# A change to a kernel

A Trainium2 kernel in raw Bass. Each change is traced through the code before it is run; then its result is given, and at the end why.

## The inputs

The reference program's inputs, by name, type and shape:

~~~text
x: float32 [100000, 96]
src: int32 [50000]
dst: int32 [50000]
edge_attr_96: float32 [50000, 96]
L0_gnn_W0: float32 [96, 96]
L0_gnn_b0: float32 [96]
L0_gnn_g0: float32 [96]
L0_gnn_be0: float32 [96]
L0_gnn_W1: float32 [96, 96]
L0_gnn_b1: float32 [96]
L0_gnn_g1: float32 [96]
L0_gnn_be1: float32 [96]
L1_gnn_W1: float32 [96, 96]
L1_gnn_b1: float32 [96]
L1_gnn_W2: float32 [96, 96]
L1_gnn_b2: float32 [96]
~~~

## The kernel

This version passes the check below. Parts that the changes do not touch are left out, as marked.

~~~python
import math
from collections import deque
from contextlib import ExitStack
import concourse.bass as bass
from concourse import mybir
class Item:
    def __init__(self, at, per, c, total):
        self.at, self.per, self.c, self.total = at, per, c, total
        self.index = c if at is None else at * per + c
    def of(self, ring, passes=0):
        slot = self.c % ring
        n = self.c // ring + passes * len(range(slot, self.total, ring))
# ... lines 13 to 17 left out
def run_steps(eng, per_turn, stages):
# ... lines 19 to 37 left out
    while t < end:
# ... lines 39 to 41 left out
        if stretch >= 3 and t > 0:
            with eng.Fori(t, t + stretch) as at:
# ... lines 44 to 154 left out
def gnn_kernel(nc, x, src, dst, edge_attr, w0, b0, g0, be0, w1, b1, g1, be1, mw1, mb1, mw2, mb2, out):
# ... lines 156 to 161 left out
    N, D = x.shape
    E = src.shape[0]
    P, S = 128, 8
    BLOCK = P * S
    BLOCKS = -(-N // BLOCK)
# ... lines 167 to 173 left out
    WIDE = D + 1
# ... lines 175 to 185 left out
    X_RING, Y_RING, HOTS, QUADS, ATTRS, ROWS_P = 10, 10, 6, 12, 5, 3
# ... lines 187 to 207 left out
    table0, table1, table2 = (nc.dram_tensor(n, (PADDED, w), fp32, kind="Internal").ap()
# ... lines 209 to 215 left out
        return v.rearrange("(a d) -> a d", a=1)
    def block_parts(it):
        return TAIL_P if it.last() else P
    def edge_parts(it):
        return TAIL_E if it.last() else P
    def groups(lag, stage):
        return (lag, stage, 4, GROUPS, 0, GROUPS)
    def behind(r, lead):
        z = lead + 4
        def at_step(d, k):
            return max(0, k - z - d)
        def blocks(d, stage, lo=0, hi=BLOCKS):
            return [(z + d, stage, 4, BLOCKS, lo, hi)]
        def halves(d, stage):
            return [(2 * z + d, stage, 8, 2 * BLOCKS, 0, 2 * BLOCKS)]
        return blocks, halves, at_step
    def first_blocks(lag, stage):
        return (lag, stage, 8, BLOCKS, 0, BLOCKS)
    def half(it):
        h, n = it.of(2)
        return it.c // 2 % 2, h, n
    def four_back(it):
        return it.at is not None or it.c >= 4
    ctx, held = ExitStack(), []
    with ctx:
        held.append(ctx)
        def sb(name, shape, dt=fp32):
            return held[-1].enter_context(nc.sbuf_tensor(name, shape, dt))
        def sbs(name, n, shape, dt=fp32):
            return [sb(f"{name}{i}_", shape, dt) for i in range(n)]
        def sem(name):
            return held[-1].enter_context(nc.semaphore(name))
        def sems(name, n):
            return [sem(f"{name}{i}") for i in range(n)]
        in_band = sb("in_band", [1, 1], i32)
        ps = [ctx.enter_context(nc.psum_tensor(f"ps{i}", [P, 2, 512], fp32)) for i in range(4)]
        ps_turn, ps_sum, ps_out = ps[0], ps[1], (ps[2], ps[3])
        lin_in, fast_weights, dst_in, src_in = sem("lin_in"), sem("fast_weights"), sem("dst_in"), sem("src_in")
        pool_set, pe_part, counted, deg_summed = sem("pool_set"), sem("pe_part"), sem("counted"), sem("deg_summed")
# ... lines 255 to 262 stand in the diff
        TURNED_EDGES, DEG_COUNTED, RANKED, TURNED_W1, TURNED_DST, TURNED_SRC, FITS_SUMMED = range(1, 8)
        fast = ExitStack()
        with fast:
            held.append(fast)
            ident_f = sb("ident_f", [P, P])
            node_at = sb("node_at", [P, S, P])
            w0a_f, mw2a_f = sb("w0a_f", [D + 1, D]), sb("mw2a_f", [D + 1, D])
            w1a_f, w1s_f = sb("w1a_f", [D + 3, D]), sb("w1s_f", [D, D])
            turn_w1 = sb("turn_w1", [D, 2])
            g0c_f, mw1s_f, mb1s_f = sb("g0c_f", [D, 1]), sb("mw1s_f", [D, D]), sb("mb1s_f", [D, 1])
            gain1_f, shift1_f = sb("gain1_f", [P, D]), sb("shift1_f", [P, D])
            dst_of, src_of = sb("dst_of", [P, SLOTS]), sb("src_of", [P, SLOTS], i32)
            ds2 = sb("ds2", [P, COLS, 2])
            starts = sb("starts", [1, SUPERS], i32)
            x_f = sbs("x_f", X_RING, [P, S, D])
            stat_a, stat_b = sbs("stat_a", 2, [P, COLS4, 3]), sbs("stat_b", 2, [P, COLS4, 3])
            scale_a, shift_a, var_a, rstd_a, var_c = (
                sbs(n, 2, [P, COLS4]) for n in ("scale_a", "shift_a", "var_a", "rstd_a", "var_c"))
            square_f, gap_f = (sb(n, [P, COLS4]) for n in ("square_f", "gap_f"))
            power_f = sbs("power_f", 3, [P, COLS4], i32)
            y_f = sbs("y_f", Y_RING, [P, S, D])
            rows_f = sbs("rows_f", 3, [P, 4 * S * (D + 3)])
            early = ExitStack()
            with early:
                held.append(early)
                ones = sb("ones", [P, P])
                edge_rows, edge_rowsf = sb("edge_rows", [P, 4, P], i32), sb("edge_rowsf", [P, 4, P])
                base_node = sb("base_node", [P, TILES])
                e_part, e_high, e_low, e_rel = (
                    sb(n, [P, TILES], i32) for n in ("e_part", "e_high", "e_low", "e_rel"))
                part_h, col_h = sb("part_h", [P, TILES], fp16), sb("col_h", [P, TILES], fp16)
                count_p, count_c = sb("count_p", [P, P, CHUNK], fp16), sb("count_c", [P, HOT_COLS, CHUNK], fp16)
                hot_p = sbs("hot_p", 2, [P, CHUNK * P], fp16)
                hot_c = sbs("hot_c", 2, [P, CHUNK * HOT_COLS], fp16)
                zeros_b = sb("zeros_b", [P, HALF], fp16)
                deg_f, root_f, recip_f, sq_f = (sb(n, [P, COLS]) for n in ("deg_f", "root_f", "recip_f", "sq_f"))
                cuts, counts = sb("cuts", [P, SUPERS]), sb("counts", [P, SUPERS])
                signs, deg_copy = sbs("signs", 2, [P, 4 * P]), sb("deg_copy", [P, COLS])
                bound, rank_f = sb("bound", [1, SUPERS]), sb("rank_f", [1, SUPERS])
# ... lines 302 to 313 left out
            x0_f = x_f + y_f
# ... lines 315 to 318 left out
            self_done, summed_f, skip_done, messages, out_done, quad_split, high_done = (
                sem(n) for n in ("self_done", "summed_f", "skip_done", "messages", "out_done",
                                 "quad_split", "high_done"))
            kept = sems("kept", X_RING)
            x_shifted, gained_f = sem("x_shifted"), sem("gained_f")
            pair_done, hot_ready_f, evicted, projected, tanh_done, normed_f = (
                sem(n) for n in ("pair_done", "hot_ready_f", "evicted", "projected", "tanh_done", "normed_f"))
            h_done, edges_relu, hide_mm, hidden_done, hidden_ones, out_mm = (
                sem(n) for n in ("h_done", "edges_relu", "hide_mm", "hidden_done", "hidden_ones", "out_mm"))
            held.pop()
        general = ExitStack()
        with general:
# ... lines 331 to 359 left out
            before = sb("before", [P, U, GROUP], bf16)
# ... lines 361 to 368 left out
            got = sbs("got", 4, [P, U, WIDE])
            attr = sbs("attr", 2, [P, U, D])
            message = sbs("message", 2, [P, U, D])
            summed = sbs("summed", 2, [P, U, WIDE])
            x_in = sbs("x_in", 4, [P, S, D])
            a_in = sbs("a_in", 2, [P, S * WIDE])
            scaled = sbs("scaled", 2, [P, S * WIDE])
            turned = sbs("turned", 2, [D + 2, BLOCK])
            hidden = sbs("hidden", 2, [D + 1, BLOCK])
            tanhs = sbs("tanhs", 4, [P, S, D])
            normed = sbs("normed", 2, [P, S, D])
            gained = sbs("gained", 2, [P, S, D])
            shifted = sbs("shifted", 2, [P, S, D])
            x1 = sbs("x1", 4, [P, S, D])
            x_ring = x_in + x1
            h_out = sbs("h_out", 4, [P, S * WIDE])
            x_plus_h = sbs("x_plus_h", 2, [P, S, D])
            stats = sbs("stats", 4, [P, S, 6])
            mean2, mdiff, m2sum, mdiff2, var, rstd, ln_a, ln_b = (
                sbs(n, 4, [P, S]) for n in ("mean2", "mdiff", "m2sum", "mdiff2", "var", "rstd", "ln_a", "ln_b"))
            stats_b = sbs("stats_b", 4, [P, S, 6])
            mean2_b, mdiff_b, m2sum_b, mdiff2_b, var_b, rstd_b, ln_b_b = (
                sbs(n + "_b", 4, [P, S]) for n in ("mean2", "mdiff", "m2sum", "mdiff2", "var", "rstd", "ln_b"))
            edges_in, EDGES_IN_0 = lin_in, 16 * 3
            weights_in, WEIGHTS_IN_0 = fast_weights, 16 * 12
            spare_zeroed, SPARE_ZEROED_0 = dst_in, 16 * SUPERS
            consts_ready, CONSTS_READY_0 = deg_summed, 1
            fill, FILL_0 = counted, SUPERS
            ones_ready, ONES_READY_0 = root_known, 2
            index_ready, INDEX_READY_0 = chunk_ready, len(CHUNKS)
            index_step, INDEX_STEP_0 = applied, BLOCKS
            tail_clear, TAIL_CLEAR_0 = chunk_used, len(CHUNKS)
            w1_ready, W1_READY_0 = src_in, 16 * SUPERS
            be0_w1, BE0_W1_0 = pe_part, FITS_SUMMED
            hot_ready = sems("hot_ready", 2)
            hot_part_ready = sems("hot_part_ready", 2)
            part_taken = sems("part_taken", 2)
            hot_used = sems("hot_used", 2)
            deg_ready, DEG_READY_0 = pool_set, SET_BANDS
# ... lines 408 to 415 stand in the diff
            d_ab = sem("d_ab")
            c_tanh, c_var, c_rstd, c_ab, c_applied, c_column, c_stored = (
                sems(n, 4) for n in ("c_tanh", "c_var", "c_rstd", "c_ab", "c_applied", "c_column", "c_stored"))
            p0_x = sems("p0_x", 8)
            d_shifted, d_gained, d_summed, d_skip, d_skip_stored = (
                sems(n, 2) for n in ("d_shifted", "d_gained", "d_summed", "d_skip", "d_skip_stored"))
            d_x, d_var, d_rstd, d_relu = (sems(n, 4) for n in ("d_x", "d_var", "d_rstd", "d_relu"))
            m_stored = sems("m_stored", 4)
            m_turned, m_evicted, m_mm1, m_hidden, m_mm2, m_out = (
                sems(n, 2) for n in ("m_turned", "m_evicted", "m_mm1", "m_hidden", "m_mm2", "m_out"))
            e_row, e_same, e_rows, e_step, e_mm, e_summed, e_added, e_attr, e_sum, e_msg = (
                sems(n, 2) for n in ("e_row", "e_same", "e_rows", "e_step", "e_mm", "e_summed", "e_added", "e_attr",
                                     "e_sum", "e_msg"))
            e_src, e_got = sems("e_src", 4), sems("e_got", 4)
            held.pop()
        def all_done(eng, ring_sems, total, passes, value):
            for j, s in enumerate(ring_sems):
                eng.wait_ge(s, value * passes * len(range(j, total, len(ring_sems))))
        def block_cols(i):
            return slice(i * S, (i + 1) * S)
        def slabs(t, w):
            return t[:, 0:S * w].rearrange("p (s d) -> p s d", s=S)
        def row_slabs(i, w):
            k = i % 4 * S * w
            return rows_f[i // 4 % 3][:, k:k + S * w].rearrange("p (s d) -> p s d", s=S)
        def batch_rows(n, w):
            return rows_f[n % 3][:, 0:4 * S * w].rearrange("p (c d) -> p c d", d=w)
        def batch_cols(n):
            return min(4, BLOCKS - 4 * n) * S
        def ends_batch(i):
            return i % 4 == 3 or i == BLOCKS - 1
        def stored_before(stage, n):
            blocks = sum(min(4, BLOCKS - 4 * m) for m in range(n % 3, BATCHES, 3))
            return 16 * (stage * blocks + sum(min(4, BLOCKS - 4 * m) for m in range(n % 3, n, 3)))
        def table_written(eng, stage):
            for j in range(3):
                eng.wait_ge(stored[j], stored_before(stage + 1, j))
        def parts_at(i):
            return TAIL_P if plan.at[i] == BLOCKS - 1 else P
# ... lines 455 to 457 left out
        def hot_free(eng, turn):
            if turn >= HOTS:
                b_layer, b_h = divmod(turn - HOTS, HOT_N)
                eng.wait_ge(pair_done, b_layer * PAIRS + plan.hot_last[b_h] + 1)
# ... lines 462 to 465 left out
            slot, n = quad_slot(layer, q)
            return 16 * sum(plan.quads[k % QUAD_N][3] for k in range(slot, n + 1, QUADS))
        def high_slot(layer, q):
            n = layer * QUAD_N + q
            return n % HIGHS, n
        def high_free(eng, turn):
            if turn >= HIGHS:
                b_layer, b_q = divmod(turn - HIGHS, QUAD_N)
                eng.wait_ge(pair_done, b_layer * PAIRS + plan.last_pair[b_q] + 1)
        def hot_view(slot, pw):
            return hot[slot][:, 0:S * pw].rearrange("e (s p) -> e s p", p=pw)
        def prologue_sync(sp):
            sp.dma_start(edge_rows[:, 0:3, :], dst[0:WHOLE * P].rearrange("(g p e) -> p g e", p=P, e=P)).then_inc(lin_in, 16)
            sp.wait_ge(dve_part, TAIL_CLEARED)
            sp.dma_start(edge_rows[0:FULL - WHOLE, 3, :], dst[WHOLE * P:FULL * P].rearrange("(p e) -> p e", e=P)
                         ).then_inc(lin_in, 16)
            sp.dma_start(edge_rows[FULL - WHOLE:FULL - WHOLE + 1, 3, 0:E - FULL * P], row(dst[FULL * P:E])
                         ).then_inc(lin_in, 16)
            for tile, w, b in ((w0a_f, w0, b0), (mw2a_f, mw2, mb2)):
                sp.dma_start(tile[0:D, :], w).then_inc(fast_weights, 16)
                sp.dma_start(tile[D:D + 1, :], row(b)).then_inc(fast_weights, 16)
            sp.dma_start(w1s_f[:, :], w1).then_inc(fast_weights, 16)
            sp.dma_start(w1a_f[D + 2:D + 3, :], row(b1)).then_inc(fast_weights, 16)
            sp.dma_start(mw1s_f[:, :], mw1).then_inc(fast_weights, 16)
            for tile, v in ((mb1s_f, mb1), (g0c_f, g0)):
                sp.dma_start(tile[:, :], v.rearrange("(d a) -> d a", a=1)).then_inc(fast_weights, 16)
            sp.dma_start(turn_w1[:, 1:2], be0.rearrange("(d a) -> d a", a=1)).then_inc(fast_weights, 16)
            for tile, v in ((gain1_f, g1), (shift1_f, be1)):
                sp.dma_start(tile[:, :], row(v).to_broadcast([P, D])).then_inc(fast_weights, 16)
            ring0 = len(x0_f)
            for i in range(BLOCKS + ring0):
                if i >= ring0:
                    k = i - ring0
                    if k == 0:
                        sp.wait_ge(dve_part, STARTS)
                    if k < SUPERS:
                        t_n, slot = plan.tiles_of[k], plan.slot_of[k]
                        r = sp.value_load(starts[0:1, k:k + 1], min_val=0, max_val=E - P * t_n)
                        for to, v, landed in ((dst_rows, dst, dst_in), (src_rows, src, src_in)):
# ... lines 505 to 510 stand in the diff
                if i < BLOCKS:
                    parts = parts_at(i)
                    sp.dma_start(x0_f[i % ring0][0:parts, :, :].rearrange("p s d -> p (s d)"),
                                 rows(x, plan.at[i], parts)).then_inc(x0_in[i // 4 % len(x0_in)], 16)
        def fast_sync(sp):
            for layer in range(2):
                table_written(sp, layer)
                w = (D + 1, D + 3)[layer]
                table, to, to_w = ((table0, table1, D + 3), (table1, table2, D + 2))[layer]
                lag = (9, 14)[layer]
                def load_in(i):
                    if i >= 4:
                        sp.wait_ge(self_done, layer * BLOCKS + i - 3)
                    sp.dma_start(in_f[i % 4][:, 0:S * w], rows(table, plan.at[i])).then_inc(in_ready[i % 4], 16)
                def load_x(i):
                    k = i % X_RING
                    if i >= X_RING:
                        if layer == 0:
                            sp.wait_ge(kept[k], 16 * (i // X_RING))
                        else:
                            sp.wait_ge(summed_f, i - X_RING + 1)
                    parts = parts_at(i)
                    sp.dma_start(x_f[k][0:parts, :, :].rearrange("p s d -> p (s d)"),
                                 rows((x, skip)[layer], plan.at[i], parts)).then_inc(x_in_f[k], 16)
                def keep_x(i):
                    k = i % X_RING
                    parts = parts_at(i)
                    sp.wait_ge(x_shifted, i + 1)
                    sp.dma_start(rows(skip, plan.at[i], parts),
                                 x_f[k][0:parts, :, :].rearrange("p s d -> p (s d)")).then_inc(kept[k], 16)
                if layer == 1:
                    for k in range(X_RING):
                        sp.wait_ge(kept[k], 16 * len(range(k, BLOCKS, X_RING)))
                for i in range(-3, BLOCKS + lag):
                    if i + 3 < BLOCKS:
                        load_in(i + 3)
                    j = i + (2, 1)[layer]
                    if 0 <= j < BLOCKS:
                        load_x(j)
# ... lines 550 to 552 left out
                    if k >= 0:
                        if layer == 0:
                            sp.wait_ge(applied, BLOCKS + k + 1)
                        sp.wait_ge(cols_done, (layer + 1) * BATCHES + k // 4 + 1)
                        sp.dma_start(rows(to, plan.at[k]), row_slabs(k, to_w).rearrange("p s d -> p (s d)")
                                     ).then_inc(stored[k // 4 % 3], 16)
# ... lines 559 to 582 left out
                                 y_f[k % Y_RING][0:parts, :, :].rearrange("p s d -> p (s d)")
                                 ).then_inc(out_stored[k % Y_RING], 16)
            for j in range(Y_RING):
                sp.wait_ge(out_stored[j], 16 * len(range(j, BLOCKS, Y_RING)))
        def prologue_pool(pool):
            pool.memset(ones[:, :], 1.0).then_inc(pool_set, 1)
            pool.memset(ident_f[:, :], 0.0).then_inc(pool_set, 1)
            pool.wait_ge(pool_set, SET_FILL)
            pool.affine_select(out=ident_f[:, :], in_=ident_f[:, :], compare_op=ALU.not_equal, fill=1.0,
                               base=0, pattern=[[-1, P]], channel_multiplier=1).then_inc(pool_set, 1)
            t = 0
            while t < TILES:
                lo, first = plan.spans[t][0], t
                while t < TILES and plan.spans[t][0] == lo:
                    t += 1
                last = pool.memset(base_node[:, first:t], float(lo * BLOCK))
            last.then_inc(pool_set, 1)
            pool.memset(zeros_b[:, :], 0.0)
            pool.iota(count_p[:, :, :], [[1, P], [0, CHUNK]], base=0, channel_multiplier=0,
                      allow_small_or_imprecise_dtypes=True)
            pool.iota(count_c[:, :, :], [[1, HOT_COLS], [0, CHUNK]], base=0, channel_multiplier=0,
                      allow_small_or_imprecise_dtypes=True).then_inc(pool_set, 1)
            for i, (t_n, (b, _)) in enumerate(zip(plan.tiles_of, plan.supers)):
                pool.memset(cuts[:, i:i + 1], 0.5 - b * BLOCK)
                last = pool.memset(bound[:, i:i + 1], float(E - P * t_n))
            last.then_inc(pool_set, 1)
            pool.iota(node_at[:, :, :], [[1, S], [S, P]], base=0, channel_multiplier=0,
                      allow_small_or_imprecise_dtypes=True)
            pool.memset(band_lo[:, :], 0.0)
            pool.memset(band_hi[:, :], 0.0).then_inc(pool_set, 1)
            pool.wait_ge(pool_set, SET_EMPTY)
            bands = sorted(plan.bands.items())
            first = len(bands) // 2
            def set_bands(some):
                for slot, (lo, hi) in some:
                    pool.memset(band_lo[:, slot:slot + 1], float(lo))
                    last = pool.memset(band_hi[:, slot:slot + 1], float(hi))
                if some[-1] == bands[-1]:
                    last.then_inc(pool_set, 1)
# ... lines 622 to 630 stand in the diff
                w = (D + 1, D + 3, D + 2)[layer]
                table = (table0, table1, table2)[layer]
                for q, (_, slot, _, n) in enumerate(plan.quads):
                    g, turn = quad_slot(layer, q)
                    if turn >= QUADS:
                        b_layer, b_q = divmod(turn - QUADS, QUAD_N)
                        pool.wait_ge(pair_done, b_layer * PAIRS + plan.last_pair[b_q] + 1)
                    for u in range(n):
                        pool.indirect_dma_start(
                            out=got_f[g][:, u * w:(u + 1) * w], out_offset=None, in_=table[:, :],
                            in_offset=bass.IndirectOffsetOnAxis(ap=src_of[:, slot + u:slot + u + 1], axis=0)
                        ).then_inc(quad_in[g], 16)
        def spread(eng, i):
            k, j = i % len(x0_f), i // 4 % 2
            eng.wait_ge(scales_done, i // 4 + 1)
            for s in range(ROWS_P):
# ... lines 647 to 653 stand in the diff
            def tick():
                if waiting and next(waiting[0], None) is None:
                    waiting.popleft()
            def rest():
                while waiting:
                    tick()
            def inverse_root(st, at, var_t, to, c):
                dve.wait_ge(v_step, at)
                dve.tensor_scalar(var_t[:, 0:c], st[:, 0:c, 2], 1.0 / D, EPS, ALU.mult, ALU.add).then_inc(v_step, 1)
                at = step.up()
                yield True
                dve.wait_ge(v_step, at)
                dve.tensor_scalar(power_f[0][:, 0:c], var_t[:, 0:c].bitcast(i32), -0.5, float(ROOT_GUESS), ALU.mult,
                                  ALU.add).then_inc(v_step, 1)
                at = step.up()
                for k in range(3):
                    y = power_f[k][:, 0:c].bitcast(fp32)
                    end = to if k == 2 else power_f[k + 1][:, 0:c].bitcast(fp32)
                    yield True
                    dve.wait_ge(v_step, at)
                    dve.tensor_tensor(square_f[:, 0:c], y, y, ALU.mult).then_inc(v_step, 1)
                    at = step.up()
                    yield True
                    dve.wait_ge(v_step, at)
                    dve.scalar_tensor_tensor(out=gap_f[:, 0:c], in0=square_f[:, 0:c], scalar=-0.5, in1=var_t[:, 0:c],
                                             op0=ALU.mult, op1=ALU.mult).then_inc(v_step, 1)
                    at = step.up()
                    yield True
                    dve.wait_ge(v_step, at)
                    dve.scalar_tensor_tensor(out=end, in0=gap_f[:, 0:c], scalar=1.5, in1=y, op0=ALU.add, op1=ALU.mult
                                             ).then_inc(v_step, 1)
                    at = step.up()
                yield True
                dve.wait_ge(v_step, at)
            def batch_free(stage, n):
                if stored_before(stage, n):
                    dve.wait_ge(stored[n % 3], stored_before(stage, n))
            mean_read = {}
            def moments(st, i, tile):
                if i % 4 == 0 and id(st) in mean_read:
                    dve.wait_ge(*mean_read[id(st)])
                for s in range(0, S, 2):
                    c = i % 4 * S + s
                    last = dve.bn_stats(st[:, c:c + 2, :].rearrange("p c k -> p (c k)"),
                                        tile[:, s:s + 2, :].rearrange("p c d -> p d c"))
                    if s < S - 2:
                        tick()
                if ends_batch(i):
                    last.then_inc(v_step, 1)
                    return step.up()
                return None
            def small0(n, at):
                c, j = batch_cols(n), n % 2
# ... lines 707 to 712 stand in the diff
                yield True
                dve.wait_ge(v_step, at)
                dve.scalar_tensor_tensor(out=shift_a[j][:, 0:c], in0=stat_a[j][:, 0:c, 1], scalar=-1.0,
                                         in1=scale_a[j][:, 0:c], op0=ALU.mult, op1=ALU.mult).then_inc(scales_done, 1)
                mean_read[id(stat_a[j])] = scales_done, n + 1
                yield True
                batch_free(0, n)
                dve.tensor_copy(batch_rows(n, D + 1)[:, 0:c, D], ds2[:, cols, 1]).then_inc(cols_done, 1)
            def degrees():
                dve.memset(edge_rows[:, 3, :], -1).then_inc(dve_part, 1)
                dve.memset(dst_rows[:, :, :], -1)
                dve.memset(src_rows[:, :, :], 0).then_inc(dve_part, 1)
                dve.wait_ge(lin_in, 16 * 3)
                dve.tensor_copy(edge_rowsf[:, :, :], edge_rows[:, :, :]).then_inc(dve_part, 1)
                dve.wait_ge(pool_set, SET_BASES)
                dve.wait_ge(pe_part, TURNED_EDGES)
                dve.tensor_tensor(e_rel[:, :], ps[1][:, 0, 0:TILES], base_node[:, :], ALU.subtract).then_inc(v_step, 1)
                dve.wait_ge(v_step, step.up())
                dve.tensor_scalar(e_part[:, :], e_rel[:, :], 3, P - 1, ALU.arith_shift_right, ALU.bitwise_and)
                dve.tensor_scalar(e_high[:, :], e_rel[:, :], 10, 3, ALU.arith_shift_right, ALU.logical_shift_left)
                dve.tensor_scalar(e_low[:, :], e_rel[:, :], S - 1, None, ALU.bitwise_and).then_inc(v_step, 1)
                dve.wait_ge(v_step, step.up())
                dve.tensor_copy(part_h[:, :], e_part[:, :])
                dve.tensor_tensor(col_h[:, :], e_high[:, :], e_low[:, :], ALU.add).then_inc(v_step, 1)
                dve.wait_ge(v_step, step.up())
                dve.wait_ge(pool_set, SET_COUNTS)
                for m, (t, n, c) in enumerate(CHUNKS):
                    if m >= 2:
                        dve.wait_ge(chunk_used, m - 1)
                    dve.tensor_tensor(hot_p[m % 2][:, 0:P * n].rearrange("e (p t) -> e p t", t=n), count_p[:, :, 0:n],
                                      part_h[:, t:t + n].unsqueeze(1).to_broadcast([P, P, n]), ALU.is_equal)
                    dve.tensor_tensor(hot_c[m % 2][:, 0:c * n].rearrange("e (c t) -> e c t", t=n), count_c[:, 0:c, 0:n],
                                      col_h[:, t:t + n].unsqueeze(1).to_broadcast([P, c, n]), ALU.is_equal
                                      ).then_inc(chunk_ready, 1)
                dve.wait_ge(pe_part, DEG_COUNTED)
                for i, b, n in plan.runs:
                    h, c = divmod(b * S, HALF)
                    last = dve.tensor_scalar(deg_f[:, i * S:(i + n) * S], ps[0][:, h, c:c + n * S], 1.0, None, ALU.add)
                    if i + n in (16, BLOCKS):
# ... lines 752 to 804 left out
            def first_pass():
                for i in range(BLOCKS):
                    k, n = i % len(x0_f), i // 4
                    dve.wait_ge(x0_in[n % len(x0_in)], 16 * (n // len(x0_in) * 4 + len(range(4 * n, min(4 * n + 4, BLOCKS)))))
                    at = moments(stat_a[n % 2], i, x0_f[k])
# ... lines 810 to 816 left out
            def layers():
# ... lines 818 to 837 left out
                def one_hots(layer, i):
                    for m in plan.pairs_at[i]:
                        h, begun = plan.hot_of[m]
                        if begun:
# ... lines 842 to 852 left out
                def small1(layer, n, at):
                    c, j = batch_cols(n), n % 2
                    cols = slice(4 * n * S, 4 * n * S + c)
                    if n >= 2:
                        if layer == 0:
                            dve.wait_ge(applied, BLOCKS + 4 * n - 4)
                        else:
                            dve.wait_ge(normed_f, 4 * n - 4)
                    else:
                        dve.wait_ge(applied, (layer + 1) * BLOCKS)
                    yield from inverse_root(stat_a[j], at, var_a[j], rstd_a[j][:, 0:c], c)
                    if layer == 1:
                        dve.scalar_tensor_tensor(out=shift_a[j][:, 0:c], in0=stat_a[j][:, 0:c, 1], scalar=-1.0,
                                                 in1=rstd_a[j][:, 0:c], op0=ALU.mult, op1=ALU.mult).then_inc(scales_done, 1)
                        mean_read[id(stat_a[j])] = scales_done, 2 * BATCHES + n + 1
                        return
                    dve.tensor_tensor(scale_a[j][:, 0:c], rstd_a[j][:, 0:c], ds2[:, cols, 0], ALU.mult
                                      ).then_inc(scales_done, 1)
                    yield True
                    batch_free(1, n)
                    dve.wait_ge(scales_done, (layer + 1) * BATCHES + n + 1)
                    dve.scalar_tensor_tensor(out=batch_rows(n, D + 3)[:, 0:c, D], in0=stat_a[j][:, 0:c, 1], scalar=1.0,
                                             in1=scale_a[j][:, 0:c], op0=ALU.mult, op1=ALU.mult).then_inc(v_step, 1)
                    mean_read[id(stat_a[j])] = v_step, step.up()
                    yield True
                    dve.tensor_copy(batch_rows(n, D + 3)[:, 0:c, D + 1:D + 3], ds2[:, cols, :]).then_inc(cols_done, 1)
                def small2(n, at):
# ... lines 880 to 882 left out
                    dve.scalar_tensor_tensor(out=rows_n[:, 0:c, D], in0=stat_b[j][:, 0:c, 1], scalar=-1.0,
                                             in1=rows_n[:, 0:c, D + 1], op0=ALU.mult, op1=ALU.mult).then_inc(cols_done, 1)
                    mean_read[id(stat_b[j])] = cols_done, 2 * BATCHES + n + 1
                def shift_x(i):
                    k = i % X_RING
                    dve.wait_ge(x_in_f[k], 16 * (i // X_RING + 1))
                    if i < X_RING:
                        dve.wait_ge(applied, BLOCKS)
# ... lines 891 to 893 left out
                for layer in range(2):
                    one_hots(layer, 0)
                    for i in range(BLOCKS + (3 if layer == 0 else 9)):
# ... lines 897 to 909 left out
                        if layer == 1 and 0 <= k < BLOCKS:
# ... lines 911 to 915 left out
                            j, to = k % X_RING, row_slabs(k, D + 2)
# ... lines 917 to 920 left out
                            dve.tensor_tensor(to[:, :, 0:D], y_f[k % Y_RING][:, :, :], x_f[j][:, :, :], ALU.add
# ... lines 922 to 924 left out
                            at = moments(stat_b[k // 4 % 2], k, to[:, :, 0:D])
# ... lines 926 to 947 left out
                    dve.wait_ge(skip_done, i + 1)
                    dve.scalar_tensor_tensor(out=o, in0=ps[3][:, :, 0:HS], scalar=0.0, in1=o, op0=ALU.max, op1=ALU.add
                                             ).then_inc(out_done, 1)
                table_written(dve, 2)
                for t in hid_f:
                    last = dve.memset(t[D:D + 1, :], 1.0)
                last.then_inc(hidden_ones, 1)
                take_messages(0)
                one_hots(2, 0)
                for i in range(BLOCKS + 3):
                    if i >= 3:
                        finish(i - 3)
                    if i + 1 < BLOCKS:
                        take_messages(i + 1)
                        one_hots(2, i + 1)
                    if i < BLOCKS:
                        skip(i)
            return degrees, first_pass, layers
        def prologue_scalar(act):
            act.wait_ge(lin_in, 16 * 3)
            act.wait_ge(pool_set, SET_RANKS)
            for i in range(SUPERS):
                if i >= 2:
                    act.wait_ge(counted, i - 1)
                act.activation(signs[i % 2][:, :], edge_rows[:, :, :].rearrange("p g e -> p (g e)"), ACT.Sign,
                               bias=cuts[:, i:i + 1], accum_out=counts[:, i:i + 1]).then_inc(counted, 1)
            act.wait_ge(dve_part, DEG_FIRST)
            act.activation(root_f[:, 0:FIRST_COLS], deg_f[:, 0:FIRST_COLS], ACT.Sqrt).then_inc(root_known, 1)
            act.wait_ge(dve_part, DEG_ALL)
            act.activation(root_f[:, FIRST_COLS:COLS], deg_f[:, FIRST_COLS:COLS], ACT.Sqrt).then_inc(root_known, 1)
            act.activation(deg_copy[:, :], deg_f[:, :], ACT.Identity, accum_out=deg_sum[:, :]).then_inc(deg_summed, 1)
            def batch_free(stage, n):
                if stored_before(stage, n):
                    act.wait_ge(stored[n % 3], stored_before(stage, n))
            for i in range(BLOCKS):
                k, n = i % len(x0_f), i // 4
                to = row_slabs(i, D + 1)
                act.wait_ge(scales_done, n + 1)
                if i % 4 == 0:
# ... lines 987 to 996 stand in the diff
                    act.wait_ge(stored[n % 3], stored_before(stage, n))
            def evict(layer, i):
                w = (D + 1, D + 3, D)[layer]
                done = layer * BLOCKS + i
                act.wait_ge(pair_done, layer * PAIRS + plan.pairs_at[i][-1] + 1)
                if layer < 2 and i >= 2:
                    act.wait_ge(projected, layer * BLOCKS + i - 1)
                if layer == 2 and i >= 2:
                    act.wait_ge(hide_mm, 2 * (i - 1))
                act.copy(z_f[i % 2][0:w, :].rearrange("p (h c) -> p h c", h=2), ps[done % 2][0:w, :, :]
                         ).then_inc(evicted, 1)
            def tanh(layer, i):
                act.wait_ge(projected, layer * BLOCKS + i + 1)
                if i >= Y_RING:
                    if layer == 0:
                        act.wait_ge(applied, BLOCKS + i - Y_RING + 1)
                    else:
                        act.wait_ge(summed_f, i - Y_RING + 1)
                for s in range(S):
                    k = s % 4 * D
                    last = act.activation(y_f[i % Y_RING][:, s, :], ps[2 + i % 2][:, s // 4, k:k + D], ACT.Tanh,
                                          scale=ds2[:, i * S + s, 0:1])
                last.then_inc(tanh_done, 1)
            def scale_rows(i):
                n = i // 4
                to, y = row_slabs(i, D + 3), y_f[i % Y_RING]
                act.wait_ge(scales_done, BATCHES + n + 1)
                if i % 4 == 0:
                    batch_free(1, n)
                for s in range(S):
                    c = i % 4 * S + s
                    last = act.activation(to[:, s, 0:D], y[:, s, :], ACT.Copy, scale=scale_a[n % 2][:, c:c + 1])
                last.then_inc(applied, 1)
            def normalize(i):
                n = i // 4
                y = y_f[i % Y_RING]
                act.wait_ge(scales_done, 2 * BATCHES + n + 1)
                for s in range(S):
                    c = i % 4 * S + s
                    last = act.activation(y[:, s, :], y[:, s, :], ACT.Identity, bias=shift_a[n % 2][:, c:c + 1],
                                          scale=rstd_a[n % 2][:, c:c + 1])
# ... lines 1038 to 1058 left out
            def edge_relu(i):
                for q in plan.quads_at[i]:
# ... lines 1061 to 1063 left out
                    for u in range(n):
                        k = u * (D + 2)
                        last = act.activation(got_f[g][:, k:k + D], got_f[g][:, k:k + D], ACT.Relu,
                                              bias=got_f[g][:, k + D:k + D + 1], scale=got_f[g][:, k + D + 1:k + D + 2])
                    last.then_inc(edges_relu, 1)
            def relu_own(i):
# ... lines 1070 to 1075 left out
                for s in range(S):
                    last = act.activation(x_f[i % X_RING][:, s, :], own[:, s, 0:D], ACT.Relu, bias=own[:, s, D:D + 1],
                                          scale=own[:, s, D + 1:D + 2])
                last.then_inc(h_done, 1)
            def hide(i):
                for h in range(2):
# ... lines 1082 to 1084 left out
                    act.activation(hid_f[i % 2][0:D, h * HB:(h + 1) * HB], ps[2][0:D, h, :], ACT.Relu,
                                   bias=mb1s_f[:, :]).then_inc(hidden_done, 1)
# ... lines 1087 to 1136 left out
        def fast_tensor(pe):
# ... lines 1138 to 1172 left out
            def project(layer, i):
                w = (D + 1, D + 3)[layer]
                to = ps[2 + i % 2]
# ... lines 1176 to 1180 left out
                for s in range(S):
                    last = pe.matmul(to[:, s // 4, s % 4 * D:(s % 4 + 1) * D], z_f[i % 2][0:w, s * P:(s + 1) * P],
# ... lines 1183 to 1218 left out
        def general_sync(sp):
# ... lines 1220 to 1249 left out
            def store0(it):
                j, n = it.of(4)
                sp.wait_ge(c_applied[j], n + 1)
                sp.sem_inc(sp_begun, 1)
# ... lines 1254 to 1256 left out
            def one_round(r, lead):
# ... lines 1258 to 1274 left out
                def group_added(it):
# ... lines 1276 to 1278 left out
                    sp.sem_inc(sp_begun, 1)
# ... lines 1280 to 1311 left out
                def store(it):
# ... lines 1313 to 1315 left out
                    else:
                        sp.wait_ge(c_applied[q], it.of(4, r + 1)[1] + 1)
                        sp.sem_inc(sp_begun, 1)
# ... lines 1319 to 1354 left out
        def shift_x(eng):
            def stage(it):
                j, n = it.of(2)
                q, m = it.of(4)
                eng.wait_ge(d_x[q], 16 * (m + 1))
                eng.wait_ge(d_summed[j], n)
                eng.tensor_tensor(shifted[j][:, :, :], x_in[q][:, :, :],
# ... lines 1362 to 1364 left out
        def add_skip(eng):
            def stage(it):
                j, n = it.of(2)
                q, m = it.of(4)
                eng.wait_ge(d_relu[q], m + 1)
                eng.wait_ge(d_skip_stored[j], 16 * n)
                eng.tensor_tensor(x_plus_h[j][:, :, :], x1[q][:, :, :], wide(h_out[q], D), ALU.add
                                  ).then_inc(d_skip[j], 1)
            return stage
        def evict(eng, copy, r):
            def stage(it):
                j, n = it.of(2, r)
                eng.wait_ge(c_turned[j], n + 1)
                eng.wait_ge(c_mm[j], n)
# ... lines 1379 to 1382 left out
        def general_pool(pool):
# ... lines 1384 to 1393 left out
            def hot_parts(it):
# ... lines 1395 to 1397 left out
                pool.sem_inc(begun, 1)
# ... lines 1399 to 1414 left out
            def one_round(r, lead):
# ... lines 1416 to 1418 left out
                def scatter(it):
# ... lines 1420 to 1423 left out
                    pool.sem_inc(begun, 1)
# ... lines 1425 to 1431 left out
                def gather(it):
                    j, n = it.of(4, r)
                    pool.wait_ge(e_src[j], n + 1)
                    pool.sem_inc(begun, 1)
# ... lines 1436 to 1452 left out
        def general_vector(dve):
# ... lines 1454 to 1545 left out
            def copy_scaled(to, of):
                return dve.tensor_scalar(to, of, 1.0, None, ALU.mult)
            def one_round(r, lead):
# ... lines 1549 to 1600 left out
                def scale(it):
# ... lines 1602 to 1671 left out
                if r == 0:
                    stages += blocks(0, scale) + blocks(6, scales1)
                    stages += blocks(6, column) + blocks(4, stats1)
                    stages += blocks(1, evict(dve, copy_scaled, r), at_step(1, GROUPS))
                elif r == 1:
                    early = at_step(0, GROUPS)
                    stages += blocks(0, scale) + blocks(6, scales1) + blocks(8, gain)
# ... lines 1679 to 1685 left out
        def general_scalar(act):
# ... lines 1687 to 1695 left out
            def relu0(it):
# ... lines 1697 to 1700 left out
                for i in range(ROWS_V, S):
                    act.activation(wide(h_out[j], D)[:, i, :], x_ring[it.of(8)[0]][:, i, :], ACT.Relu,
                                   bias=ln_b[j][:, i:i + 1], scale=ln_a[j][:, i:i + 1])
                act.activation(h_out[j][:, 0:ROWS_V * D], tanhs[j][:, 0:ROWS_V, :].rearrange("p s d -> p (s d)"), ACT.Relu
                               ).then_inc(c_applied[j], 1)
            run_steps(act, 8, [first_blocks(2, relu0)])
            def one_round(r, lead):
# ... lines 1708 to 1732 left out
                def apply(it):
                    q, m = it.of(4, r + 1)
                    act.wait_ge(c_ab[q], 2 * m + 2)
                    if r == 1:
                        j, n = it.of(2)
                        act.wait_ge(d_gained[j], n)
                        to = normed[j][:, :, :]
                    else:
                        act.wait_ge(c_stored[q], 32 * m)
                        to = wide(h_out[q], WIDE)
                    for i in range(S):
                        last = act.activation(to[:, i, 0:D], tanhs[q][:, i, :], ACT.Identity,
                                              bias=ln_b[q][:, i:i + 1], scale=ln_a[q][:, i:i + 1])
                    last.then_inc(c_applied[q], 1)
                def apply2(it):
# ... lines 1748 to 1754 left out
                    for i in range(S):
                        last = act.activation(wide(h_out[q], D)[:, i, :], x1[q][:, i, :], ACT.Relu,
                                              bias=ln_b_b[q][:, i:i + 1], scale=rstd_b[q][:, i:i + 1])
# ... lines 1758 to 1764 left out
                def hide(it):
# ... lines 1766 to 1769 left out
                    act.activation(hidden[j][0:D, h * HB:(h + 1) * HB], ps_out[0][0:D, h, :],
                                   ACT.Relu, bias=mb1s[:, :]).then_inc(m_hidden[h], 1)
# ... lines 1772 to 1877 left out
        def either(eng, fast_path, general_path):
            eng.wait_ge(dve_part, FLAGGED)
            flag = eng.value_load(in_band[0:1, 0:1], min_val=0, max_val=1)
            with eng.If(flag > 0):
                fast_path()
            with eng.Else():
# ... lines 1884 to 1922 left out
~~~

## The check

Each version is built for the chip and then run in the instruction-level simulator with its race detector on. The run must end, and the outputs must be finite and agree with the reference within bounds. A version can fail by a data race, a semaphore race, a deadlock, NaN or inf, wrong values, a read of memory that it has not written, or a refusal by the build. The simulator fills memory that was never written with NaN and refuses most reads of bytes that still belong to an earlier tile.

## Change 1, to the kernel above

~~~diff
--- before.py
+++ after.py
@@ -255,8 +255,8 @@
         dve_part, chunk_ready, chunk_used, root_known, v_step = (
             sem(n) for n in ("dve_part", "chunk_ready", "chunk_used", "root_known", "v_step"))
         stored, x0_in = sems("stored", 3), sems("x0_in", (X_RING + Y_RING) // 4)
-        applied, cols_done, scales_done, spread_done = (
-            sem(n) for n in ("applied", "cols_done", "scales_done", "spread_done"))
+        applied, cols_done, scales_done, spread_done, spread_step = (
+            sem(n) for n in ("applied", "cols_done", "scales_done", "spread_done", "spread_step"))
         TAIL_CLEARED, CLEARED, EDGES_READY, DEG_FIRST, DEG_ALL, STARTS, W1_READY, DST_READY, SRC_READY, FITS, FLAGGED = (
             range(1, 12))
         SET_ONES, SET_FILL, SET_IDENT, SET_BASES, SET_COUNTS, SET_RANKS, SET_EMPTY, SET_BANDS = range(1, 9)
@@ -408,8 +408,7 @@
             deg_root, DEG_ROOT_0 = dve_part, FLAGGED
             newton_step, NEWTON_STEP_0 = cols_done, BATCHES
             dis_ready = sem("dis_ready")
-            begun = sem("begun")
-            sp_begun = sem("sp_begun")
+            begun, sp_begun = spread_step, spread_step
             c_in, c_scaled, c_turned, c_evicted, c_mm = (
                 sems(n, 2) for n in ("c_in", "c_scaled", "c_turned", "c_evicted", "c_mm"))
             c_step, d_step = sem("c_step"), sem("d_step")
@@ -505,6 +504,7 @@
                             sp.dma_start(to[slot % P:slot % P + t_n, slot // P, :],
                                          v[ds(r, P * t_n)].rearrange("(t e) -> t e", e=P)).then_inc(landed, 16)
                     sp.wait_ge(applied, k + 1)
+                    sp.wait_ge(spread_done, k + 1)
                     sp.wait_ge(cols_done, k // 4 + 1)
                     sp.dma_start(rows(table0, plan.at[k]), row_slabs(k, D + 1).rearrange("p s d -> p (s d)")
                                  ).then_inc(stored[k // 4 % 3], 16)
@@ -622,9 +622,12 @@
             set_bands(bands[:first])
             for i in range(BLOCKS):
                 spread(pool, i)
+                if i >= 1:
+                    spread_relu(pool, i - 1)
                 if first < len(bands):
                     set_bands(bands[first:first + 5])
                     first += 5
+            spread_relu(pool, BLOCKS - 1)
         def fast_pool(pool):
             for layer in range(3):
                 table_written(pool, layer)
@@ -647,7 +650,14 @@
                 c = i % 4 * S + s
                 last = eng.tensor_scalar(x0_f[k][:, s, :], x0_f[k][:, s, :], scale_a[j][:, c:c + 1],
                                          shift_a[j][:, c:c + 1], ALU.mult, ALU.add)
-            last.then_inc(spread_done, 1)
+            last.then_inc(spread_step, 1)
+        def spread_relu(eng, i):
+            k, n = i % len(x0_f), i // 4
+            if i % 4 == 0 and stored_before(0, n):
+                eng.wait_ge(stored[n % 3], stored_before(0, n))
+            eng.wait_ge(spread_step, i + 1)
+            eng.tensor_scalar(row_slabs(i, D + 1)[:, 0:ROWS_P, 0:D], x0_f[k][:, 0:ROWS_P, :], 0.0, None, ALU.max
+                              ).then_inc(spread_done, 1)
         def vector_parts(dve):
             step = Count()
             waiting = deque()
@@ -707,6 +717,7 @@
                 cols = slice(4 * n * S, 4 * n * S + c)
                 if n >= 2:
                     dve.wait_ge(applied, 4 * n - 4)
+                    dve.wait_ge(spread_step, 4 * n - 4)
                 yield from inverse_root(stat_a[j], at, var_a[j], rstd_a[j][:, 0:c], c)
                 dve.tensor_tensor(scale_a[j][:, 0:c], rstd_a[j][:, 0:c], ds2[:, cols, 0], ALU.mult).then_inc(v_step, 1)
                 at = step.up()
@@ -987,10 +998,9 @@
                     batch_free(0, n)
                 for s in range(ROWS_P, S):
                     c = i % 4 * S + s
-                    act.activation(to[:, s, 0:D], x0_f[k][:, s, :], ACT.Relu, bias=shift_a[n % 2][:, c:c + 1],
-                                   scale=scale_a[n % 2][:, c:c + 1])
-                act.wait_ge(spread_done, i + 1)
-                act.activation(to[:, 0:ROWS_P, 0:D], x0_f[k][:, 0:ROWS_P, :], ACT.Relu).then_inc(applied, 1)
+                    last = act.activation(to[:, s, 0:D], x0_f[k][:, s, :], ACT.Relu, bias=shift_a[n % 2][:, c:c + 1],
+                                          scale=scale_a[n % 2][:, c:c + 1])
+                last.then_inc(applied, 1)
         def fast_scalar(act):
             def batch_free(stage, n):
                 if stored_before(stage, n):
~~~

### Trace

1. The hunks, in order.
   - 255: a new semaphore `spread_step`, beside `spread_done`.
   - 408: `begun` and `sp_begun` become names for `spread_step`; two semaphore allocations go.
   - 505: SP adds `sp.wait_ge(spread_done, k + 1)` before storing block k from `rows_f` to `table0`.
   - 622: Pool calls `spread_relu(pool, i - 1)` after `spread(pool, i)`, and once more after the loop.
   - 647: `spread` increments `spread_step`; the new `spread_relu` reads `x0_f[k]` slabs 0 to 2, writes the same slabs of `row_slabs(i, D + 1)` and increments `spread_done`.
   - 707: `small0` adds a DVE wait on `spread_step`.
   - 987: ScalarE loses its wait on `spread_done` and its Relu over slabs 0 to 2; `applied` moves to the last of slabs 3 to 7.

2. Names and operands. `spread_step` is made before all its users. `spread_relu` uses `row_slabs` and `stored_before`, both defined above it. Its operands are fp32 SBUF tiles: output `[P, 3, D]` with slab step D+1, input `[P, 3, D]` with step D. There is no PSUM operand, so the Trainium skill's ban on GpSimd touching PSUM (the PSUM page) is respected. `0.0, None, ALU.max` is the one-operation form of `tensor_scalar`. `max(x, 0)` equals the removed Relu. `last` on ScalarE is bound, since `range(3, 8)` has five trips.

3. Does Pool read its own slabs before they land? `spread(i)` issues three in-place `tensor_scalar` instructions, the third incrementing. `spread_relu(0)` follows `spread(1)` and waits for `spread_step` 1; `spread_relu(5)` waits for 6; the last waits for BLOCKS. The Trainium skill's GPSIMD page says an instruction completes when all eight cores have drained their writes, and the tensor engine page gives a strict FIFO per core. The third completion therefore covers the first two. While the wait for 6 is pending, `spread(6)` may raise the count to 7, but only after 6 in the same FIFO. All prologue increments come from Pool, so no other increment can meet the wait early. This closes.

4. Can `spread_relu` overwrite rows still being stored? `rows_f[i // 4 % 3]` serves batches n and n-3. At i = 12, n = 3, it waits `stored[0] >= stored_before(0, 3)` = 16 * 4 = 64, all of batch 0's stores. At i = 24 the value is 128. For n below 3 the value is 0 and the buffer has no earlier tenant. Blocks 13 to 15 follow on the same queue. Batch n cannot add to `stored` early, because its stores now require its own `spread_done`. ScalarE writes slabs 3 to 7, DVE writes column D, and Pool writes 0:D of slabs 0 to 2, so the writers are disjoint.

5. Does SP store or reload too early? For block k it waits `applied` k+1 (slabs 3 to 7), `spread_done` k+1 (slabs 0 to 2) and `cols_done` k//4+1 (column D). It then loads block k+20 into `x0_f[k % 20]`. ScalarE's reads are covered by `applied`, and Pool's reads by `spread_done`. The tail iterations run to BLOCKS+ring0-1, so k reaches BLOCKS-1. This closes.

6. The removed wait made `applied` imply the spread. Who relied on that? `small0(n)` rewrites `scale_a[n % 2]` and `shift_a[n % 2]`, last read for batch n-2, blocks up to 4n-5. The added wait is 4n-4: for n = 2 it is 4, covering blocks 0 to 3; for n = 3 it is 8. `small1(0, n)` with n below 2 waits only `applied` BLOCKS before rewriting `scale_a`. Its moments need layer 0 outputs from `tanh`, hence `projected`, `pair_done` and rows gathered from `table0`. Pool gathers after `table_written`, which needs every store, and SP issued those after `spread_done`. Pool's coefficient reads are therefore ordered by that chain.

7. Other users of the tiles in the fast path. SP's `load_x` into `x_f` follows its own waits for all of `spread_done`. DVE's `shift_x` waits `x_in_f`, filled by those loads. `tanh` writes `y_f` after `projected`, through the same table chain. `scale_rows` in layer 1 waits `batch_free(1, n)`, whose count includes every stage 0 store of that buffer. None depends on `applied` alone for Pool's slabs.

8. Is there a cycle? Take batch n. Pool's `spread_relu(4n)` waits for the stores of blocks 4n-12 to 4n-9. Those need `spread_done` up to 4n-8; Pool has already passed `spread_relu(4n - 1)`. They need `cols_done` n-2, issued by DVE for a batch earlier than the `scales_done` n+1 that `spread(4n + 1)` consumed. `small0(n)` needs `spread_step` 4n-4, while Pool can reach `spread(4n - 1)` with batch n-1's scales. Block 4n+3's load sits behind store 4n-17, also older. Every edge points backwards. Bands are still set between spreads, and Pool's new store wait begins only at block 12; the DVE lines that consume the bands are left out.

9. The alias. `pool.sem_inc(begun, 1)` and `sp.sem_inc(sp_begun, 1)` now raise one semaphore from two engines. Can these meet a prologue wait? Pool's come after its final `spread_relu`. SP's come after its wait for the last `spread_done`; that follows all spreads, which follow every `scales_done`, and so every `small0` wait on DVE. No prologue wait remains pending. Is either name waited on in the general path? No printed line does so. Reused semaphores with a waited base carry an offset such as `INDEX_STEP_0`; these carry none. General lines are partly left out.

10. The general path overlays the fast tiles' memory. `index_step, INDEX_STEP_0 = applied, BLOCKS` is a base that formerly covered Pool's spread too. SP enters after all of `spread_done`, with loads ordered behind SP. Whether DVE or ScalarE writes overlaid `x_f` or `rows_f` bytes on `applied` alone is decided on lines left out. No printed line shows such a write.

11. Weighing: the riskiest new access is Pool's write of `row_slabs` against the store of the older batch, closed by `eng.wait_ge(stored[n % 3], stored_before(0, n))`. The store's own read is closed by `sp.wait_ge(spread_done, k + 1)`, and the coefficient reuse by the added `spread_step` wait. What remains is the weakened `applied` at the entry to the general path and the shared `begun`, neither shown to fail. The forecast is a pass.

Verdict before the run: it passes the check (chance of passing: 77 in 100).

### Result

The version passed the check. It also gave the right result on a Trainium2 chip.

## Why change 1 passed

A near version failed with a data race:

~~~text
RaceCondition: Single-core race (core 0)
WRITE(scale_a0_) without proper synchronization with prior op READ(scale_a0_) which is Pool instruction #641, but this WRITE is only synchronized with Pool instructions through #183.
Prior Instruction I-6321 :  PL TensorScalarPtr wait:S[scales_done]>=1 out=[dt.float32@x_f0__set:[[768, 128], [1, 96]]] in=[dt.float32@x_f0__set:[[768, 128], [1, 96]], dt.float32@scale_a0__set:[[32, 128], [1, 1]], dt.float32@shift_a0__set:[[32, 128], [1, 1]]] op0=AluOpType.mult reverse0=False op1=AluOpType.add reverse1=False apply_transpose=False is_tensor_scalar_addr=False is_scalar_tensor_tensor=False is_tensor_tensor_scan=False negate_second_output=False 
[cut]
~~~

From that version to this one:

~~~diff
--- before.py
+++ after.py
@@ -718,4 +718,5 @@
                 if n >= 2:
                     dve.wait_ge(applied, 4 * n - 4)
+                    dve.wait_ge(spread_step, 4 * n - 4)
                 yield from inverse_root(stat_a[j], at, var_a[j], rstd_a[j][:, 0:c], c)
                 dve.tensor_tensor(scale_a[j][:, 0:c], rstd_a[j][:, 0:c], ds2[:, cols, 0], ALU.mult).then_inc(v_step, 1)
~~~

The riskiest place is the reuse of `scale_a[n % 2]` and `shift_a[n % 2]`. Before the change, ScalarE ran `act.wait_ge(spread_done, i + 1)` before it incremented `applied`, so DVE's `dve.wait_ge(applied, 4 * n - 4)` also covered Pool's reads of the coefficients in `spread`. The change drops that wait, so `applied` now speaks only for ScalarE's slabs 3 to 7.

The added `dve.wait_ge(spread_step, 4 * n - 4)` restores the order. Batch 2 waits for 4, so Pool has finished blocks 0 to 3, the earlier users of `scale_a[0]`.

The near version lacks only that line. Its message names a Pool `TensorScalarPtr` that reads `scale_a0_` under `scales_done` at least 1 and works on `x_f0_`: with both facts, block 0 of `spread`. The racing write to `scale_a0_` was ordered with Pool only through #183, short of #641. The write's own instruction is cut off; it is likely the `scale_a[j]` write in `small0(2)`.

The rule, from the code and the message, is that, with no drain or barrier between, overwriting an operand needs a wait that covers each other compute engine still reading it. The new `rows_f` writes are closed separately by the waits on `stored` and `spread_done`.

The trace in hindsight. Step 6 decided it: the removed wait had made `applied` cover Pool, and `4n-4` covers blocks up to `4n-5`, the last users of that buffer. The near version's race confirms this.

Step 7 has one false phrase, "`scale_rows` in layer 1". It waits `BATCHES + n + 1`, the count that `small1` produces for layer index 0, and fills the rows for `table1`; only the stage is 1. The conclusion stands, since `batch_free(1, n)` does count every stage 0 store of that buffer.

The counts in steps 4 and 8 (64, 128, `4n-12` to `4n-9`, `4n-17`) recount correctly. Step 6's chain through the layer 0 moments, step 9 on the shared semaphore and step 10 on the overlaid memory rested partly on left-out lines; the pass settles them for the paths the check ran.

To carry over. When work moves so that one engine no longer waits for another before its increment, find each wait on that increment that also protected the other engine's reads, here the coefficient buffers reused every second batch, and check that a wait on the other engine replaces it.
